# Retention attention block with adaptive layer norm and top-2 mixture of experts

A Trainium2 kernel in raw Bass, and a series of changes to it. Each change is traced through the code, then its result is given.

The kernel walks over four batches of 512 tokens, overlapping the projections and retention of one batch with the group norm, output projection and routing of the batch before. Five engine queues are ordered only by explicit semaphores, and the PSUM banks are handed round by two rings, `front` and `tail`, whose `full` and `drained` counts pair each fill with its reader. Pool scatters the routed token rows into `routed` in DRAM, grouped by expert. After the batch loop every engine runs a tail that finishes the last batch while the first `EARLY` expert tiles are already computed. Loops over the remaining tiles follow, and Pool adds each tile's result into the output with an accumulating indirect DMA.

## The inputs

The reference program's inputs, by name, type and shape:

~~~text
L0_attn_x: float32 [4, 512, 256]
L0_attn_wq: float32 [256, 256]
L0_attn_bq: float32 [256]
L0_attn_wk: float32 [256, 256]
L0_attn_bk: float32 [256]
L0_attn_wv: float32 [256, 256]
L0_attn_bv: float32 [256]
L0_attn_wg: float32 [256, 256]
L0_attn_bg: float32 [256]
L0_attn_wo: float32 [256, 256]
L0_attn_bo: float32 [256]
L0_attn_gn_w: float32 [256]
L0_attn_gn_b: float32 [256]
L0_attn_gamma: float32 [16]
L0_ffn_gate_kernel: float32 [256, 8]
L0_ffn_w0_kernel: float32 [8, 256, 512]
L0_ffn_w1_kernel: float32 [8, 256, 512]
L0_ffn_wo_kernel: float32 [8, 512, 256]
L0_c: float32 [4, 256]
L0_wmod: float32 [256, 1536]
~~~

## The kernel

This version passes the check below. Parts that the changes do not touch are left out, as marked.

~~~python
from contextlib import ExitStack
import concourse.bass as bass
from concourse import mybir
F32 = mybir.dt.float32
F32R = mybir.dt.float32r
I32 = mybir.dt.int32
U32 = mybir.dt.uint32
ALU = mybir.AluOpType
ACT = mybir.ActivationFunctionType
AX = mybir.AxisListType
P = 128
B, S, D = 4, 512, 256
H, DH = 16, 16
FT = D // P
HPT = H // FT
NC = S // P
NTOK = B * S
E, F = 8, 512
KF = F // P
TOPK = 2
EPS = 1e-5
COMB, TOK, GB, ROW = D, D + E, D + E + 1, D + E + 1 + D
META = ROW - D
REGION = NTOK + P
PAD_ROW = E * REGION
N_TILES = (NTOK * TOPK + E * (P - 1)) // P
EARLY = 9
assert EARLY <= -(-((B - 2) * S * TOPK - E * (P - 1)) // P)
WE = FT * F * 2 + KF * D
CH = 64
NCH = S // CH
PAIRS = 4
SETS = 2
# ... lines 34 to 56 left out
LATER = ("h2T0", "h2T1", "logits", "rank")
class Ring:
# ... lines 59 to 66 left out
    def drain_of(self, i):
        w = self.who[i]
        return self.drained[w], self.who[:i + 1].count(w)
    def drains(self, b, name):
        return self.drain_of(self.place[b, name])
    def free(self, b, name, back=None):
        i = self.place[b, name] - (back or len(self.banks))
        return self.drain_of(i) if i >= 0 else None
def adaln_block(nc, x, wq, bq, wk, bk, wv, bv, wg, bg, wo, bo, gn_w, gn_b, gamma,
                gate_k, w0, w1, wo_e, c, wmod, out):
    ctx = ExitStack()
    with ctx:
        offset = {}
        def sb(name, shape, dt=F32):
            offset[name] = nc.sbuf_base
            return ctx.enter_context(nc.sbuf_tensor(name, shape, dt))
        def sem(name):
            return ctx.enter_context(nc.semaphore(name))
        ctx.enter_context(nc.allow_non_contiguous_dma(reason="small vectors"))
        routed = nc.dram_tensor("routed", [PAD_ROW + P, ROW], F32, kind="Internal").ap()
        gb_dram = nc.dram_tensor("gb_dram", [B, D], F32, kind="Internal").ap()
        gsc_dram = nc.dram_tensor("gsc_dram", [B, 3 * D], F32, kind="Internal").ap()
# ... lines 89 to 175 left out
        ps = [ctx.enter_context(nc.psum_tensor(f"ps{i}", [P, 512], F32)) for i in range(8)]
# ... lines 177 to 211 left out
        SMALL, CONSTS = 16 * 9, 12
        SCATTERS = 16 * TOPK * NC
# ... lines 214 to 218 left out
        def run_steps(eng, step, first=0):
            loops = (N_TILES - 1 - EARLY) // 4
            for i in range(first, EARLY):
                step(i, i)
            eng.wait_ge(tab_ready, 4)
            with eng.Fori(0, loops) as j:
                loop_loads[0] = 2 * j
# ... lines 226 to 252 left out
        def wait(eng, pair):
            if pair is not None:
                eng.wait_ge(pair[0], pair[1])
# ... lines 256 to 263 left out
        def _(sp):
# ... lines 265 to 291 left out
            def store_x(b, done_sem):
                wait(sp, tail.drains(b, "wo23"))
                sp.dma_start(out_v[b], xs[:, b * NC:(b + 1) * NC, :]).then_inc(done_sem, 16)
            def fill_gb(b):
# ... lines 296 to 316 left out
            def load_rows(i, s):
                r = sp.value_load(table(i)[0:1, 0, bass.ds(i, 1)], min_val=0, max_val=PAD_ROW)
                sp.wait_ge(row_used, i + 1)
                sp.dma_start(rows[s % 2], routed[bass.ds(r, P), :]).then_inc(row_in[s % 2], 16)
            sp.wait_ge(tab_ready, 2)
            sp.wait_ge(scattered, SCATTERS * (B - 2))
            for i in range(EARLY):
# ... lines 324 to 331 left out
                if i == 7:
# ... lines 333 to 335 left out
                    for e in range(E):
                        r = sp.value_load(padi[0:1, e:e + 1], min_val=0, max_val=PAD_ROW - P)
                        sp.dma_start(routed[bass.ds(r, P), :], tmpl).then_inc(pad_out, 16)
            sp.wait_ge(tab_ready, 4)
            sp.wait_ge(tmpl_out, 16)
            sp.wait_ge(pad_out, 16 * E)
# ... lines 342 to 353 left out
        def _(pool):
# ... lines 355 to 392 left out
            def group_power(b):
                wait(pool, tail.drains(b, "gn"))
                g.tensor_tensor(grs[:, :], gve[:, :], mhalf[:, 0:FT], ALU.pow).then_inc(grstd, 1)
            def decay_q(b, ft):
                if b == 0 and ft == 0:
                    pool.wait_ge(setup_done, 1)
                pool.wait_ge(qt_ready, FT * b + ft + 1)
                g.tensor_tensor(qd[:, ft, :].rearrange("p (c n) -> p c n", c=NCH),
                                qT[:, ft, :].rearrange("p (c n) -> p c n", c=NCH),
                                qdec[:, ft, 0:CH].unsqueeze(1).broadcast_to([P, NCH, CH]),
                                ALU.mult).then_inc(qd_ready, 1)
# ... lines 404 to 412 left out
            def scale_wo(b):
                if b:
                    pool.wait_ge(tail.full, tail.filled(b - 1, "wo23"))
                pool.wait_ge(ga_in[b % 2], 16 * (b // 2 + 1))
                g.tensor_tensor(wob[:, :, :], wo_s[:, :, :], ga_bc[:, b % 2:b % 2 + 1, :].broadcast_to([P, FT, D]),
                                ALU.mult).then_inc(wob_ready, 1)
            def add_bias(b):
# ... lines 420 to 423 left out
                pool.wait_ge(xn_ready, NC * b + NC)
                pool.wait_ge(bog_ready, b + 1)
                g.tensor_tensor(xb, xb, bog.broadcast_to([P, NC, D]), ALU.add).then_inc(x1_ready, 1)
            def scatter(b, tiles):
                if 0 in tiles:
                    settle(pool, [(idx_ready, b + 1), (row_ready, b + 1), (gb_rows, 16 * NC * (b + 1)),
                                  (h2_ready, b + 1)], pool_passed)
                for t in tiles:
                    for k in range(TOPK):
                        g.indirect_dma_start(routed, bass.IndirectOffsetOnAxis(ap=idx[:, k, t:t + 1], axis=0),
                                             h2[:, t, :], None).then_inc(scattered, 16)
            pool.sem_inc(added_ok, 4)
            pool.wait_ge(const_ready, CONSTS)
            first_scale(0)
            for b in range(B):
                p = b - 1
                if p >= 0:
                    group_power(p)
                    pool.wait_ge(gn_ab, p + 1)
                decay_q(b, 0)
                decay_q(b, 1)
                if p >= 1:
                    scatter(p - 1, range(NC))
                if p >= 0:
                    second_scale(p)
                if b == 0:
                    for later in range(1, B):
                        first_scale(later)
                    pool.wait_ge(wo_in, 16 * 2)
                scale_wo(b)
                add_bias(b)
                if p >= 0:
                    modulate(p)
            group_power(B - 1)
            scatter(B - 2, range(NC))
            second_scale(B - 1)
            def weights_lo(i, s):
# ... lines 461 to 464 left out
            def add_rows(i, s, first=False):
                if not first:
                    pool.wait_ge(added, 16 * i)
                    pool.sem_inc(added_ok, 1)
                settle(pool, [(y_done, i + 3)], pool_passed)
                g.indirect_dma_start(out, bass.IndirectOffsetOnAxis(
                    ap=meta[s % 4][:, TOK - D:TOK - D + 1].bitcast(I32), axis=0), ey[s % 2], None,
                    compute_op=ALU.add).then_inc(added, 16)
                if not (isinstance(i, int) and not EARLY <= i + 3 < N_TILES):
                    weights_lo(i + 3, s + 3)
            pool.wait_ge(x2_out, 16 * (B - 1))
            pool.wait_ge(prod_ready, FT * B)
            g.memset(tmpl, 0.0).then_inc(tmpl_zero, 1)
            pool.wait_ge(tmpl_zero, 1)
            g.iota(tmpl[:, TOK:TOK + 1].bitcast(I32), [[0, 1]], base=NTOK, channel_multiplier=1).then_inc(tmpl_ready, 1)
            for i in range(EARLY):
                add_rows(i, i, first=i == 0)
                if i == 2:
                    modulate(B - 1)
                if i in (2, 3):
                    scatter(B - 1, (2 * i - 4, 2 * i - 3))
                if i == EARLY - 4:
                    pool.wait_ge(tab_ready, 4)
            pool.wait_ge(x2_last, 16)
            loops = (N_TILES - 3 - EARLY) // 4
            with pool.Fori(0, loops) as j:
                for s in range(EARLY, EARLY + 4):
                    add_rows(4 * j + s, s)
            for i in range(EARLY + 4 * loops, N_TILES):
                add_rows(i, i)
        @block.scalar
        def _(act):
            a = nc.scalar
            act.wait_ge(c_in, 16)
            a.activation(c_t, c_s, ACT.Silu).then_inc(silu_c, 1)
            act.dma_start(bq_s[:, :], col(bq)).then_inc(bq_in, 16)
            for s, v in ((bk_s, bk), (bg_s, bg), (gnw_s, gn_w), (gnb_s, gn_b)):
                act.dma_start(s[:, :], col(v)).then_inc(small_in, 16)
            act.dma_start(bv_bc[:, :], bv.partition_broadcast(P)).then_inc(small_in, 16)
# ... lines 504 to 508 left out
            def normed(b):
                act.wait_ge(shift1, b + 1)
                if b:
                    act.wait_ge(tail.full, tail.filled(b - 1, "stO"))
                for t in range(NC):
                    i = NC * b + t
                    a.activation(xn[:, t, :], tile_of_x(i), ACT.Identity, scale=rs1[:, i:i + 1],
                                 bias=nmr1[:, i:i + 1]).then_inc(xn_ready, 1)
# ... lines 517 to 522 left out
            def queries(b):
                for ft in range(FT):
# ... lines 525 to 530 left out
                    last.then_inc(front.drained["act"], 1)
            def keys(b, ft):
                act.wait_ge(front.full, front.filled(b, f"k{ft}"))
                a.activation(kT[:, ft, :], front.bank(b, f"k{ft}")[:, :], ACT.Identity,
                             bias=bk_s[:, ft:ft + 1]).then_inc(front.drained["act"], 1)
            def gate(b, ft):
                act.wait_ge(front.full, front.filled(b, f"g{ft}"))
                a.activation(z[:, ft, :], front.bank(b, f"g{ft}")[:, :], ACT.Silu,
                             bias=bg_s[:, ft:ft + 1]).then_inc(front.drained["act"], 1)
            def group_normed(b):
                act.wait_ge(gn_ab, b + 1)
                for ft in range(FT):
                    for r in range(2):
                        a.activation(ro[:, ft, :].rearrange("p (t r n) -> p t r n", r=2, n=CH)[:, :, r, :],
                                     ret_of(r, ft), ACT.Identity, scale=gA[:, ft:ft + 1],
                                     bias=gB[:, ft:ft + 1]).then_inc(ro_ready, 1)
            def h2_features(b, tiles=range(FT)):
                for ft in tiles:
                    act.wait_ge(tail.full, tail.filled(b, f"h2T{ft}"))
                    a.activation(h2T[b][:, ft, :], tail_bank(b, f"h2T{ft}")[:, :], ACT.Identity,
                                 scale=cb1T[:, ft, b:b + 1], bias=sbT[:, ft, b:b + 1]).then_inc(tail.drained["act"], 1)
            def second_normed(b):
                act.wait_ge(shift2, b + 1)
                if b:
                    act.wait_ge(scattered, SCATTERS * b)
                for t in range(NC):
                    a.activation(h2[:, t, 0:D], tile_of_x(NC * b + t), ACT.Identity, scale=rs2[:, t:t + 1],
                                 bias=nmr2[:, t:t + 1]).then_inc(h2n_ready, 1)
            def top_tanh(b):
                act.wait_ge(vd_ready, b + 1)
                a.activation(vt[:, :], vd[:, :], ACT.Tanh, scale=0.5).then_inc(vt_ready, 1)
            normed(0)
            act.wait_ge(modT_ready, 2)
            features(0)
            act.wait_ge(par_ready, 3)
            for b in range(B):
                p, final = b - 1, b == B - 1
                queries(b)
                if b == 0:
                    act.wait_ge(small_in, SMALL)
                if p >= 0:
                    group_normed(p)
                keys(b, 0)
                keys(b, 1)
                gate(b, 0)
                if not final:
                    gate(b, 1)
                if p >= 0:
                    second_normed(p)
                if not final:
                    normed(b + 1)
                if p >= 0:
                    if p == 0:
                        act.wait_ge(mod2_ready, 2)
                    h2_features(p)
                if not final:
                    features(b + 1)
                if p >= 0:
                    top_tanh(p)
            b = B - 1
            gate(b, 1)
            act.sem_inc(it_act, 1)
            def turn_back(i, s):
                act.wait_ge(it_full, i + 3)
                act.wait_ge(dn_full, i + 1)
                a.copy(eit[s % 2], ps[5][:, :].rearrange("p (k n) -> p k n", k=KF)).then_inc(it_act, 1)
            def silu_part(i, s):
                act.wait_ge(up0_full, i + 1)
                act.wait_ge(in_done, i + 1)
                a.activation(eth[s % 2], up_ps[s % 2][0][:, :], ACT.Silu).then_inc(silu_done, 1)
            def weights_hi(i, s, which):
                if isinstance(i, int) and i == EARLY:
                    act.wait_ge(tab_ready, 4)
                    act.wait_ge(we_in, 16 * 3 * E)
                e = act.value_load(table(i)[0:1, 1, bass.ds(i, 1)], min_val=0, max_val=E - 1)
                if not (isinstance(i, int) and i == EARLY):
                    settle(act, [((up0_full, up1_full)[which], i)], act_passed)
                a.copy(w_hi[which], expert_up(e, which)).then_inc(w_hi_ready[which], 1)
            def act_step(i, s, between=None):
                if not (isinstance(i, int) and not 0 <= i - 1 < N_TILES):
                    turn_back(i - 1, s - 1)
# ... lines 612 to 628 left out
        def _(dve):
# ... lines 630 to 636 left out
                def wait(self):
                    dve.wait_ge(self.s, self.k)
# ... lines 639 to 720 left out
            def rows_v(b, n, t0):
                dve.wait_ge(front.full, front.filled(b, n))
                for t in range(2):
                    ins = v.tensor_tensor(heads(vx[:, t0 + t, :], H // 2),
                                          front.bank(b, n)[:, t * D:(t + 1) * D]
                                          .rearrange("p (j q d) -> p j q d", q=2, d=DH),
                                          bv_bc[:, :].rearrange("p (j q d) -> p j q d", q=2, d=DH), ALU.add)
                    if t:
                        ins.then_inc(front.drained["dve"], 1)
                    else:
                        fr.inc(ins)
            def rows_k(b):
                for n, c0 in (("kd01", 0), ("kd23", 2)):
                    dve.wait_ge(front.full, front.filled(b, n))
                    v.tensor_tensor(kd[:, c0:c0 + 2, :].rearrange("p c (h d) -> p c h d", d=DH),
                                    front.bank(b, n)[:, :].rearrange("p (c h d) -> p c h d", c=2, d=DH),
                                    kdec[:, :].unsqueeze(1).unsqueeze(3).broadcast_to([P, 2, H, DH]),
                                    ALU.mult).then_inc(front.drained["dve"], 1)
            def states(b):
                dve.wait_ge(qd_ready, FT * b + FT)
                for r, n in enumerate(("stE", "stO")):
                    dve.wait_ge(tail.full, tail.filled(b, n))
                    for ft in range(FT):
# ... lines 744 to 750 left out
                        else:
                            ins.then_inc(st_masked, 1)
                wait(dve, tail.drains(b, "stO"))
                dve.wait_ge(st_masked, 2 * b + 2)
                flat = [t[:, :, :, :].rearrange("p f d c -> p (f d c)") for t in (state, gch, stm)]
# ... lines 756 to 765 left out
            def group_stats(b):
                dve.wait_ge(pv_done, SETS * b + SETS)
                for ft in range(FT):
                    for r in range(2):
                        tl.inc(v.bn_stats(gst[:, ft, r, :], ret[r][:, ft * NC * CH:(ft + 1) * NC * CH]))
                tl.wait()
                tl.inc(v.bn_aggr(gmv[:, 0, :], gst[:, 0, :, :]))
                v.bn_aggr(gmv[:, 1, :], gst[:, 1, :, :]).then_inc(gn_stat, 1)
            def group_center(b):
                dve.wait_ge(gn_full, b + 1)
                gb_ = tail.bank(b, "gn")
                tl.link(v.tensor_copy(gav[:, :, :], gb_[:, 0:2 * FT].rearrange("p (k m) -> p k m", k=FT)))
                tl.link(v.tensor_tensor(gd[:, :], gmv[:, :, 0], gav[:, :, 0], ALU.subtract))
                v.tensor_tensor(gd2[:, :], gd[:, :], gd[:, :], ALU.mult).then_inc(gn_dev, 1)
            def group_variance(b):
                dve.wait_ge(tail.full, tail.filled(b, "gn"))
                v.scalar_tensor_tensor(out=gve[:, :], in0=tail.bank(b, "gn")[:, 8:8 + FT], scalar=EPS,
                                       in1=gav[:, :, 1], op0=ALU.add, op1=ALU.add).then_inc(tail.drained["dve"], 1)
            def group_scale(b):
                dve.wait_ge(grstd, b + 1)
                tl.link(v.tensor_tensor(gA[:, :], grs[:, :], gnw_s[:, :], ALU.mult))
                tl.link(v.tensor_tensor(gt[:, :], gav[:, :, 0], gA[:, :], ALU.mult))
                v.tensor_tensor(gB[:, :], gnb_s[:, :], gt[:, :], ALU.subtract).then_inc(gn_ab, 1)
            def gated(b):
                wait(dve, front.drains(b, f"g{FT - 1}"))
                for ft in range(FT):
                    dve.wait_ge(ro_ready, 2 * FT * b + 2 * ft + 2)
                    v.tensor_tensor(ro[:, ft, :], ro[:, ft, :],
                                    z[:, ft, :],
                                    ALU.mult).then_inc(prod_ready, 1)
            def attention_out(b):
                dve.wait_ge(x1_ready, b + 1)
                for n, t0 in (("wo01", 0), ("wo23", 2)):
                    dve.wait_ge(tail.full, tail.filled(b, n))
                    att = tail.bank(b, n)[:, :].rearrange("p (t d) -> p t d", t=2)
                    xv = xs[:, NC * b + t0:NC * b + t0 + 2, :]
                    v.tensor_tensor(xv, xv, att, ALU.add).then_inc(tail.drained["dve"], 1)
                    wait(dve, tail.drains(b, n))
                    for t in range(t0, t0 + 2):
                        tl.inc(v.bn_stats(st2[:, t, :], tile_of_x(NC * b + t)))
                norm_moments(tl, st2, mv2, ve2[:, :], nm2[:, :], ve2_ready)
# ... lines 807 to 810 left out
            def choose_top(b):
                wait(dve, tail.drains(b, "logits"))
                for t in range(NC):
                    tl.inc(v.max(mx[:, t, :], lg[:, t, :]))
# ... lines 815 to 839 left out
            def places(b):
                dve.wait_ge(tail.full, tail.filled(b, "rank"))
                rk = tail_bank(b, "rank")
                for t in range(NC):
                    tl.link(v.tensor_tensor(carry[:, t + 1, :], carry[:, t, :],
                                            rk[:, 64 + E * t:64 + E * t + E], ALU.add))
                v.tensor_tensor(pos[:, :, :], rk[:, 0:NC * E].rearrange("p (t e) -> p t e", e=E),
                                carry[:, 0:NC, :], ALU.add).then_inc(tail.drained["dve"], 1)
            def rows_of_tokens(b):
                wait(dve, tail.drains(b, "rank"))
                dve.wait_ge(row_ready, b + 1)
                tl.link(v.tensor_tensor(pos[:, :, :], pos[:, :, :], ebase[:, :].unsqueeze(1).broadcast_to([P, NC, E]), ALU.add))
                for k in range(TOPK):
                    tl.inc(v.tensor_tensor(posk[:, k, :, :], oh[:, k, :, :], pos[:, :, :], ALU.mult))
                tl.wait()
                tl.link(v.tensor_reduce(posf[:, :, :], posk[:, :, :, :], AX.X, ALU.add))
                v.tensor_copy(idx[:, :, :], posf[:, :, :]).then_inc(idx_ready, 1)
                tl.link(v.tensor_copy(carry[:, 0, :], carry[:, NC, :]))
            def tiles_of_experts(rnd):
                if rnd:
                    tb.link(v.tensor_tensor(padr[:, :], carry[0:1, 0, :], ebase[0:1, :], ALU.add))
                    v.tensor_copy(padi[:, :], padr[:, :]).then_inc(pad_ready, 1)
                else:
                    tb.link(v.tensor_copy(carry_early[:, :], carry[:, 0, :]))
                    tb.link(v.memset(done[:, :], 0.0))
                    v.tensor_scalar(base0[:, :], ecol[:, :], float(REGION), float(-PAD_ROW), ALU.mult, ALU.add)\
                        .then_inc(pad_early, 1)
# ... lines 867 to 871 left out
            def tiles_before(rnd):
                table_full(rnd, 1, "counts")
                ins = v.tensor_scalar(cnti[:, :], table_ps(rnd, "counts")[0:E, 0:1], float(P - 1) * rnd, None, ALU.add)
                if rnd:
                    tb.link(ins)
                else:
                    ins.then_inc(tail.drained["dve"], 1)
                    wait(dve, tail.drains(B - 1, "counts"))
                tb.link(v.tensor_scalar(cnti[:, :], cnti[:, :], 7, None, ALU.logical_shift_right))
                tb.link(v.tensor_copy(tlf[:, :], cnti[:, :]))
                v.tensor_tensor(tls[:, :], tlf[:, :], done[:, :], ALU.subtract).then_inc(tls_ready, 1)
            def tile_columns(rnd):
# ... lines 884 to 888 left out
                else:
                    ins.then_inc(tail.drained["dve"], 1)
                    wait(dve, tail.drains(B - 1, "firsts"))
                tb.inc(v.tensor_tensor(enc[:, :], stc[:, :], tls[:, :], ALU.add))
                tb.link(v.scalar_tensor_tensor(out=bas[:, :], in0=stc[:, :], scalar=float(-P), in1=base0[:, :],
# ... lines 894 to 906 left out
            def table_rows(rnd):
                table_full(rnd, 3, "fold")
                if rnd:
                    tb.link(v.tensor_copy(tabi[1][:, :, 0:EARLY], tabi[0][:, :, 0:EARLY]))
                lo, hi = (EARLY, N_TILES) if rnd else (0, EARLY)
                src = table_ps(rnd, "fold")
                v.tensor_scalar(tabi[rnd][:, 0, lo:hi], src[0:1, 128 + lo:128 + hi], float(PAD_ROW), None,
                                ALU.add).then_inc(tab_ready, 1)
                ins = v.tensor_copy(tabi[rnd][:, 1, lo:hi], src[0:1, 128 + N_TILES + lo:128 + N_TILES + hi])
                if rnd:
                    ins.then_inc(tab_ready, 1)
                else:
                    ins.then_inc(tail.drained["dve"], 1)
                    wait(dve, tail.drains(B - 1, "fold"))
                    dve.sem_inc(tab_ready, 1)
                dve.wait_ge(tab_ready, 2 * rnd + 2)
            for b in range(B):
                p, last = b - 1, b == B - 1
                if p >= 0:
                    group_stats(p)
                    group_center(p)
                    if p >= 1:
                        places(p - 1)
                    group_variance(p)
                    group_scale(p)
                    if p >= 1:
                        rows_of_tokens(p - 1)
                    if last:
                        tiles_of_experts(0)
                    gated(p)
                rows_v(b, "v01", 0)
                rows_k(b)
                if p >= 0:
                    attention_out(p)
                if last:
                    tiles_before(0)
                rows_v(b, "v23", 2)
                fr.wait()
                if b == 0:
                    first_stats(1)
                states(b)
                if last:
                    tile_columns(0)
                if b == 0:
                    first_stats(2)
                masks(b, 0)
                if last:
                    table_rows(0)
                if b == 0:
                    first_stats(3)
                masks(b, 1)
                if p >= 0:
                    take_logits(p)
                    choose_top(p)
                    choose_places(p)
                    choose_weights(p)
            def take_rows(i, s):
                dve.wait_ge(rt_full, i + 1)
                turned = ps[4][:, 0:D].rearrange("p (k n) -> p k n", k=FT)
                if early(i):
                    v.tensor_copy(rT[s % 2], turned).then_inc(rt_dve, 1)
                else:
                    v.tensor_copy(rT_hi[s % 2], turned).then_inc(rt_hi, 1)
                    dve.wait_ge(rt_hi, i + (1 - EARLY))
                    v.tensor_tensor(rT_lo[s % 2], turned, rT_hi[s % 2].bitcast(F32), ALU.subtract).then_inc(rt_dve, 1)
                dve.wait_ge(added_ok, i + 1)
                v.tensor_copy(meta[s % 4][:, :].bitcast(I32), rows[s % 2][:, D:ROW].bitcast(I32)).then_inc(row_used, 1)
            def hidden(i, s):
                dve.wait_ge(up1_full, i + 1)
                dve.wait_ge(silu_done, i + 1)
                dve.wait_ge(it_full, i + 1)
                v.tensor_tensor(ein[s % 2], eth[s % 2], up_ps[s % 2][1][:, :], ALU.mult).then_inc(in_done, 1)
# ... lines 979 to 986 left out
                e = dve.value_load(table(i)[0:1, 1, bass.ds(i, 1)], min_val=0, max_val=E - 1)
                dve.wait_ge(w_hi_ready[0], i + (1 - EARLY))
                v.tensor_tensor(w_lo[0], expert_up(e, 0), w_hi[0].bitcast(F32), ALU.subtract)\
                    .then_inc(w_lo_ready[0], 1)
            def dve_step(i, s, hidden_made=False):
                const = isinstance(i, int)
                if not hidden_made and not (const and not 0 <= i - 1 < N_TILES):
                    hidden(i - 1, s - 1)
                if not (const and not 0 <= i - 2 < N_TILES):
                    weighted(i - 2, s - 2)
                if not (const and not 0 <= i + 1 < N_TILES):
                    take_rows(i + 1, s + 1)
                if not (const and not EARLY <= i + 1 < N_TILES):
                    weights_lo(i + 1, s + 1)
            b = B - 1
            dve.sem_inc(row_used, 2)
            dve.sem_inc(in_done, 2)
            dve.sem_inc(y_done, 2)
            group_stats(b)
            group_center(b)
            take_rows(0, 0)
            places(b - 1)
            group_variance(b)
            group_scale(b)
            rows_of_tokens(b - 1)
            take_rows(1, 1)
            gated(b)
            hidden(0, 0)
            attention_out(b)
            take_rows(2, 2)
            hidden(1, 1)
            for i in range(2, 8):
                dve_step(i, i, hidden_made=i == 2)
                if i == 3:
                    take_logits(b)
                    choose_top(b)
                    choose_places(b)
                    choose_weights(b)
                elif i == 4:
                    places(b)
                    rows_of_tokens(b)
                    tiles_of_experts(1)
                elif i == 5:
# ... lines 1030 to 1036 left out
        def _(pe):
# ... lines 1038 to 1055 left out
            def turn_x(b):
                for ft in range(FT):
# ... lines 1058 to 1063 left out
                    last.then_inc(front.full, 1)
            def project(b, w, s, ft):
                n = f"{w}{ft}"
                wait(pe, front.free(b, n))
                for k in range(FT):
                    last = mm(front.bank(b, n)[:, :], s[:, k, ft * P:(ft + 1) * P], hT[:, k, :],
                              start=k == 0, stop=k == FT - 1)
                last.then_inc(front.full, 1)
            def rows_k(b):
                wait(pe, front.drains(b, "k1"))
                for n, c0 in (("kd01", 0), ("kd23", 2)):
                    wait(pe, front.free(b, n))
                    for c in range(2):
                        for ft in range(FT):
                            last = tr(front.bank(b, n)[:, c * D + ft * P:c * D + (ft + 1) * P],
                                      kT[:, ft, (c0 + c) * P:(c0 + c + 1) * P], ident[:, :])
                    last.then_inc(front.full, 1)
            def rows_v(b, n, t0):
                wait(pe, front.free(b, n))
                for t in range(2):
                    for k in range(FT):
                        last = mm(front.bank(b, n)[:, t * D:(t + 1) * D], hT[:, k, (t0 + t) * P:(t0 + t + 1) * P],
                                  wv_s[:, k, :], start=k == 0, stop=k == FT - 1)
                last.then_inc(front.full, 1)
            def state_parts(b):
                wait(pe, front.drains(b, "kd23"))
                wait(pe, front.drains(b, "v23"))
                for n in ("stE", "stO"):
                    wait(pe, tail_free(b, n))
# ... lines 1093 to 1118 left out
            def from_states(b):
                pe.wait_ge(qd_ready, FT * b + FT)
                pe.wait_ge(state_ready, b + 1)
                pe.wait_ge(ro_ready, 2 * FT * b)
                for c in range(1, NCH):
                    r, t = c % 2, c // 2
# ... lines 1125 to 1130 left out
            def values(b, u):
                wait(pe, front.drains(b, f"s{u}{PAIRS - 1}"))
                for t in range(2):
                    for i in range(FT):
# ... lines 1135 to 1146 left out
            def average(b):
                pe.wait_ge(gn_stat, b + 1)
                wait(pe, tail_free(b, "gn"))
                mm(tail.bank(b, "gn")[:, 0:2 * FT], blkavg[:, :], gmv[:, :, :].rearrange("p k m -> p (k m)"),
                   start=True, stop=True).then_inc(gn_full, 1)
            def average_dev(b):
                pe.wait_ge(gn_dev, b + 1)
                mm(tail.bank(b, "gn")[:, 8:8 + FT], blkavg[:, :], gd2[:, :], start=True, stop=True)\
                    .then_inc(tail.full, 1)
            def out_rows(b):
                pe.wait_ge(wob_ready, b + 1)
                pe.wait_ge(prod_ready, FT * b + FT)
                for n, t0 in (("wo01", 0), ("wo23", 2)):
                    wait(pe, tail_free(b, n))
                    for t in range(2):
                        for k in range(FT):
                            last = mm(tail.bank(b, n)[:, t * D:(t + 1) * D], ro[:, k, (t0 + t) * P:(t0 + t + 1) * P],
                                      wob[:, k, :], start=k == 0, stop=k == FT - 1)
                    last.then_inc(tail.full, 1)
            def turn_h2(b, tiles=range(FT)):
                pe.wait_ge(h2n_ready, NC * b + NC)
                for ft in tiles:
                    n = f"h2T{ft}"
                    wait(pe, tail_free(b, n))
                    for t in range(NC):
                        last = tr(tail_bank(b, n)[:, t * P:(t + 1) * P], h2[:, t, ft * P:(ft + 1) * P], ident[:, :])
                    last.then_inc(tail.full, 1)
            def router(b):
                wait(pe, tail_free(b, "logits"))
                wait(pe, tail.drains(b, "h2T1"))
                for t in range(NC):
                    for k in range(FT):
                        last = mm(tail_bank(b, "logits")[:, t * E:(t + 1) * E], h2T[b][:, k, t * P:(t + 1) * P],
                                  gate_s[:, k, :], start=k == 0, stop=k == FT - 1)
                last.then_inc(tail.full, 1)
            def rank(b):
                wait(pe, tail_free(b, "rank"))
                pe.wait_ge(msk_ready, b + 1)
                mv = msk[:, :, :].rearrange("p t e -> p (t e)")
                mm(tail_bank(b, "rank")[:, 0:NC * E], tri[:, :], mv, start=True, stop=True)
                mm(tail_bank(b, "rank")[:, 64:64 + NC * E], ones[:, :], mv, start=True, stop=True).then_inc(tail.full, 1)
            def counts(rnd):
                if rnd:
                    pe.wait_ge(pad_ready, 1)
                    dst, full = table_ps(1, "counts"), table_pe
                else:
                    pe.wait_ge(pad_early, 1)
                    wait(pe, tail_free(B - 1, "counts"))
                    dst, full = table_ps(0, "counts"), tail.full
                rows_so_far = carry[:, 0, :] if rnd else carry_early[:, :]
                mm(dst[0:E, 0:1], rows_so_far, ident[:, 0:1], start=True, stop=True).then_inc(full, 1)
# ... lines 1198 to 1205 left out
            def fold(rnd):
                pe.wait_ge(tls_ready, 2 * rnd + 2)
                if rnd:
                    dst, full = table_ps(1, "fold"), table_pe
                else:
                    wait(pe, tail_free(B - 1, "fold"))
                    dst, full = table_ps(0, "fold"), tail.full
                mm(dst[0:1, 128:128 + 2 * N_TILES], ones[0:E, 0:1], tab[:, :, :].rearrange("e a n -> e (a n)"),
                   start=True, stop=True).then_inc(full, 1)
            def turn_rows(i, s):
                pe.wait_ge(row_in[s % 2], 16 * row_loads(i, s))
                if not (isinstance(i, int) and i < 1):
                    pe.wait_ge(rt_dve, i)
                for k in range(FT):
                    last = tr(ps[4][:, k * P:(k + 1) * P], rows[s % 2][:, k * P:(k + 1) * P], ident[:, :])
                last.then_inc(rt_full, 1)
            turn_x(0)
            for k in range(FT):
                for m in range(4):
                    last = mm(ps[6][32 * m:32 * m + 32, 0:D], siluT[:, k, :],
                              wmod_s[:, k, 2 * D + m * D:2 * D + (m + 1) * D],
                              start=k == 0, stop=k == FT - 1, skip_group_check=True)
            mod_columns(2, 3)
            mod_columns(3, 4).then_inc(setup_pe, 1)
            pe.wait_ge(w_in, 16 * 4)
            for b in range(B):
                p, final = b - 1, b == B - 1
                wait(pe, front.drains(b, "hT1"))
                project(b, "q", wq_s, 0)
                if b == 0:
                    pe.wait_ge(mod2_ready, 2)
                if p >= 1:
                    rank(p - 1)
                if p >= 0:
                    average(p)
                project(b, "q", wq_s, 1)
                if p >= 0:
                    average_dev(p)
                project(b, "k", wk_s, 0)
                project(b, "k", wk_s, 1)
                rows_v(b, "v01", 0)
                rows_k(b)
                if p >= 0:
                    out_rows(p)
                if final:
                    counts(0)
                rows_v(b, "v23", 2)
                project(b, "g", wg_s, 0)
                if b == 0:
                    pe.wait_ge(setup_done, 1)
                    pe.wait_ge(wo_in, 16 * 2)
                state_parts(b)
                if not final:
                    project(b, "g", wg_s, 1)
                scores(b, 0, range(PAIRS))
                if final:
                    firsts(0)
                from_states(b)
                if final:
                    fold(0)
                if p >= 0:
                    turn_h2(p)
                scores(b, 1, (0, 1))
                scores(b, 1, (2, 3))
                if p >= 0:
                    router(p)
                values(b, 0)
                if not final:
                    turn_x(b + 1)
                values(b, 1)
            def weights(e, o, n):
                return we[:, bass.ds(e, 1), o:o + n].rearrange("p a n -> p (a n)")
            def up_early(i, s, e, which, done):
                for k in range(FT):
                    last = mm(up_ps[s % 2][which][:, :], rT[s % 2][:, k, :],
                              weights(e, (which * FT + k) * F, F), start=k == 0, stop=k == FT - 1)
                last.then_inc(done, 1)
            def up(i, s, which, done):
                dst = up_ps[s % 2][which][:, :]
                pe.wait_ge(w_hi_ready[which], i + (1 - EARLY))
                for k in range(FT):
                    mm(dst, rT_hi[s % 2][:, k, :], w_hi[which][:, k * F:(k + 1) * F], start=k == 0, stop=False)
                    mm(dst, rT_lo[s % 2][:, k, :], w_hi[which][:, k * F:(k + 1) * F], start=False, stop=False)
                pe.wait_ge(w_lo_ready[which], i + (1 - EARLY))
                for k in range(FT):
                    last = mm(dst, rT_hi[s % 2][:, k, :], w_lo[which][:, k * F:(k + 1) * F],
                              start=False, stop=k == FT - 1)
                last.then_inc(done, 1)
# ... lines 1294 to 1307 left out
            def upward(i, s, e, which, full):
                if early(i):
                    up_early(i, s, e, which, full)
                else:
                    up(i, s, which, full)
            def pe_step(i, s, between=None, before_second=None, before_down=None):
                e = None
                const = isinstance(i, int)
                here = not (const and i >= N_TILES)
                before = not (const and not 0 <= i - 1 < N_TILES)
                if here:
                    if early(i):
                        e = pe.value_load(table(i)[0:1, 1, bass.ds(i, 1)], min_val=0, max_val=E - 1)
                    pe.wait_ge(rt_dve, i + 1)
                    pe.wait_ge(in_done, i + 1)
                    upward(i, s, e, 0, up0_full)
                if between is not None:
                    between()
                if before:
                    turn_hidden(i - 1, s - 1)
                if not (const and i + 1 >= N_TILES):
                    turn_rows(i + 1, s + 1)
                if before_second is not None:
                    before_second()
                if here:
                    upward(i, s, e, 1, up1_full)
                if before_down is not None:
                    before_down()
                if before:
                    down(i - 1, s - 1)
            b = B - 1
            pe.wait_ge(we_in, 16 * 3 * E)
            pe.sem_inc(it_full, 2)
            pe.sem_inc(dn_full, 2)
            project(b, "g", wg_s, 1)
            average(b)
            rank(b - 1)
            pe.wait_ge(tab_ready, 2)
            wait(pe, front.drains(b, f"s1{PAIRS - 1}"))
            turn_rows(0, 0)
            average_dev(b)
            pe_step(0, 0)
            pe.wait_ge(ro_ready, 2 * FT * B)
            def banks_drained():
                wait(pe, front.drains(b, "g1"))
            pe_step(1, 1, between=banks_drained, before_second=lambda: out_rows(b),
                    before_down=lambda: wait(pe, tail.drains(b, "wo23")))
            pe_step(2, 2)
            pe_step(3, 3, between=lambda: turn_h2(b, [0]), before_second=lambda: turn_h2(b, [1]),
                    before_down=lambda: router(b))
            pe_step(4, 4, between=lambda: rank(b))
            pe_step(5, 5, before_down=lambda: counts(1))
            pe_step(6, 6, between=lambda: firsts(1))
            pe_step(7, 7, between=lambda: fold(1))
            run_steps(pe, pe_step, first=8)
_INS = ["attn_x", "attn_wq", "attn_bq", "attn_wk", "attn_bk", "attn_wv", "attn_bv", "attn_wg", "attn_bg", "attn_wo",
        "attn_bo", "attn_gn_w", "attn_gn_b", "attn_gamma", "ffn_gate_kernel", "ffn_w0_kernel", "ffn_w1_kernel",
        "ffn_wo_kernel", "c", "wmod"]
def kernel(**inputs):
    import numpy as _np
    import concourse.bacc as _bacc
    from concourse import mybir as _mybir
    from concourse.bass_utils import run_bass_kernel_spmd as _run
    nc = _bacc.Bacc("TRN2", target_bir_lowering=False, num_devices=1)
    arrays, args = {}, []
    for name in _INS:
        a = _np.ascontiguousarray(inputs[f"L0_{name}"])
        arrays[f"in_{name}_dram"] = a
        args.append(nc.dram_tensor(f"in_{name}_dram", a.shape, _mybir.dt.from_np(a.dtype), kind="ExternalInput").ap())
    o = nc.dram_tensor("out_0_dram", [NTOK + P, D], F32, kind="ExternalOutput").ap()
# ... lines 1378 to 1381 left out
~~~

## The check

Each version is built for the chip and then run in the instruction-level simulator with its race detector on. The run must end, and the outputs must be finite and agree with the reference within bounds. A version can fail by a data race (a PSUM bank conflict among them), a semaphore race, a deadlock, NaN or inf, wrong values, a read of memory that it has not written, or a refusal by the build. The simulator fills memory that was never written with NaN and refuses most reads of bytes that still belong to an earlier tile.

## Change 1, to the kernel above

~~~diff
--- before.py
+++ after.py
@@ -481,8 +481,8 @@
                 add_rows(i, i, first=i == 0)
                 if i == 2:
                     modulate(B - 1)
-                if i in (2, 3):
-                    scatter(B - 1, (2 * i - 4, 2 * i - 3))
+                if i in (4, 5):
+                    scatter(B - 1, (2 * i - 8, 2 * i - 7))
                 if i == EARLY - 4:
                     pool.wait_ge(tab_ready, 4)
             pool.wait_ge(x2_last, 16)
@@ -568,16 +568,15 @@
                 queries(b)
                 if b == 0:
                     act.wait_ge(small_in, SMALL)
+                keys(b, 0)
                 if p >= 0:
                     group_normed(p)
-                keys(b, 0)
                 keys(b, 1)
+                if p >= 0:
+                    second_normed(p)
                 gate(b, 0)
                 if not final:
                     gate(b, 1)
-                if p >= 0:
-                    second_normed(p)
-                if not final:
                     normed(b + 1)
                 if p >= 0:
                     if p == 0:
@@ -928,18 +927,18 @@
                     if p >= 1:
                         places(p - 1)
                     group_variance(p)
-                    group_scale(p)
                     if p >= 1:
                         rows_of_tokens(p - 1)
                     if last:
                         tiles_of_experts(0)
+                    group_scale(p)
                     gated(p)
                 rows_v(b, "v01", 0)
-                rows_k(b)
                 if p >= 0:
                     attention_out(p)
                 if last:
                     tiles_before(0)
+                rows_k(b)
                 rows_v(b, "v23", 2)
                 fr.wait()
                 if b == 0:
@@ -1002,13 +1001,13 @@
             dve.sem_inc(row_used, 2)
             dve.sem_inc(in_done, 2)
             dve.sem_inc(y_done, 2)
+            take_rows(0, 0)
             group_stats(b)
             group_center(b)
-            take_rows(0, 0)
             places(b - 1)
             group_variance(b)
+            rows_of_tokens(b - 1)
             group_scale(b)
-            rows_of_tokens(b - 1)
             take_rows(1, 1)
             gated(b)
             hidden(0, 0)
@@ -1234,21 +1233,21 @@
                 project(b, "q", wq_s, 0)
                 if b == 0:
                     pe.wait_ge(mod2_ready, 2)
+                project(b, "q", wq_s, 1)
                 if p >= 1:
                     rank(p - 1)
                 if p >= 0:
                     average(p)
-                project(b, "q", wq_s, 1)
+                project(b, "k", wk_s, 0)
                 if p >= 0:
                     average_dev(p)
-                project(b, "k", wk_s, 0)
                 project(b, "k", wk_s, 1)
                 rows_v(b, "v01", 0)
-                rows_k(b)
                 if p >= 0:
                     out_rows(p)
                 if final:
                     counts(0)
+                rows_k(b)
                 rows_v(b, "v23", 2)
                 project(b, "g", wg_s, 0)
                 if b == 0:
@@ -1272,6 +1271,10 @@
                 values(b, 0)
                 if not final:
                     turn_x(b + 1)
+                else:
+                    pe.wait_ge(tab_ready, 2)
+                    wait(pe, front.drains(b, f"s1{PAIRS - 1}"))
+                    turn_rows(0, 0)
                 values(b, 1)
             def weights(e, o, n):
                 return we[:, bass.ds(e, 1), o:o + n].rearrange("p a n -> p (a n)")
@@ -1340,23 +1343,18 @@
             pe.sem_inc(it_full, 2)
             pe.sem_inc(dn_full, 2)
             project(b, "g", wg_s, 1)
+            rank(b - 1)
             average(b)
-            rank(b - 1)
-            pe.wait_ge(tab_ready, 2)
-            wait(pe, front.drains(b, f"s1{PAIRS - 1}"))
-            turn_rows(0, 0)
-            average_dev(b)
-            pe_step(0, 0)
-            pe.wait_ge(ro_ready, 2 * FT * B)
+            pe_step(0, 0, before_second=lambda: average_dev(b))
+            out_rows(b)
             def banks_drained():
                 wait(pe, front.drains(b, "g1"))
-            pe_step(1, 1, between=banks_drained, before_second=lambda: out_rows(b),
-                    before_down=lambda: wait(pe, tail.drains(b, "wo23")))
+            pe_step(1, 1, between=banks_drained, before_down=lambda: wait(pe, tail.drains(b, "wo23")))
             pe_step(2, 2)
             pe_step(3, 3, between=lambda: turn_h2(b, [0]), before_second=lambda: turn_h2(b, [1]),
                     before_down=lambda: router(b))
             pe_step(4, 4, between=lambda: rank(b))
-            pe_step(5, 5, before_down=lambda: counts(1))
+            pe_step(5, 5, between=lambda: counts(1))
             pe_step(6, 6, between=lambda: firsts(1))
             pe_step(7, 7, between=lambda: fold(1))
             run_steps(pe, pe_step, first=8)
~~~

The change reorders batch-loop and tail work on the four engine queues, moves `turn_rows(0, 0)` ahead of `values(b, 1)` in the last batch, and drops the tail's `ro_ready` wait. Two things are to be checked: whether `ps[4]` is free and its row load can complete when `turn_rows(0, 0)` runs there, and whether `out_rows(b)` orders `group_normed`'s reads before `pe_step(1, 1)` reuses their banks.

`turn_rows(0, 0)` keeps both of its waits, `tab_ready` 2 and the drain of s13, and `values(b, 1)` opens with that same drain. The kernel above, given as correct, issues it behind `project(b, "g", wg_s, 1)` without awaiting g1's drain, and ahead of `average_dev(b)`, on which `group_normed(b)` depends. So `ps[4]` is neither g1's bank nor a `ret` bank. Of the tail fills, only the logits of `router(p)` can still be open at the new place; the drain awaited there is a `front` one, which points to `ps[4]` being a `front` bank. The load waits for `scattered` 256, batches 0 and 1, and for `row_used` 1, seeded by `dve.sem_inc(row_used, 2)`. The vector queue first needs `values(b, 1)` in `group_stats(b)`, at `pv_done` 8, behind that seed and behind `take_rows(0, 0)`. No circle forms.

`group_normed` adds 4 to `ro_ready` per batch, 16 in all. `out_rows(b)` waits for `prod_ready` 8, whose last increment comes from `gated(b)` at `ft` 1, itself behind `ro_ready` 16. It now precedes `pe_step(1, 1)`, so the deleted wait is implied. What `gated(b)` needs, `turn_rows(1, 1)` and `average_dev(b)`, is issued earlier, inside `pe_step(0, 0)`.

Verdict: it passes the check.

Result: the version passed the check.

## Change 2, on top of change 1

~~~diff
--- before.py
+++ after.py
@@ -439,7 +439,6 @@
                 p = b - 1
                 if p >= 0:
                     group_power(p)
-                    pool.wait_ge(gn_ab, p + 1)
                 decay_q(b, 0)
                 decay_q(b, 1)
                 if p >= 1:
~~~

The change removes Pool's wait on `gn_ab` between `group_power(p)` and `decay_q(b, 0)` in the batch loop. Two things are to be checked: whether the remaining waits order `from_states(p)`'s reads of `qd` before `decay_q(b, 0)` overwrites it, and whether `group_scale(p)` has read `grs` before the next `group_power` writes it.

`decay_q(b, 0)` follows `group_power(p)` on Pool, and that function opens with `wait(pool, tail.drains(b, "gn"))` for batch p. The drain is the increment of `group_variance(p)`, which waits for `tail.full` from `average_dev(p)`. On the tensor queue `average_dev(p)` is issued in batch b, after all of batch p, `from_states(p)` included. The Trainium skill's page "TensorE: Matmul & The Clock Gate" states that matmuls complete in program order. The wait that remains therefore already covers every read of the old `qd`.

`group_scale(p)` reads `grs` into `gA`, derives `gt` and `gB` from it, and raises `gn_ab` with `gB`. `group_normed(p)` awaits that count, `gated(p)` awaits its `ro_ready`, and `out_rows(p)` awaits `prod_ready` from `gated(p)`. `values(b, 1)` comes later on the tensor queue and brings `pv_done` to 2b + 2, which `group_stats(b)` needs. From there `group_center(b)`, `average_dev(b)` and `group_variance(b)` lead to the drain that the next `group_power` awaits. `grs` is rewritten only after its reader is done.

Verdict: it passes the check.

Result: the version passed the check.

## Change 3, on top of change 2

~~~diff
--- before.py
+++ after.py
@@ -576,6 +576,9 @@
                 gate(b, 0)
                 if not final:
                     gate(b, 1)
+                if p >= 0:
+                    second_normed(p)
+                if not final:
                     normed(b + 1)
                 if p >= 0:
                     if p == 0:
@@ -930,14 +933,13 @@
                         rows_of_tokens(p - 1)
                     if last:
                         tiles_of_experts(0)
-                    group_scale(p)
                     gated(p)
                 rows_v(b, "v01", 0)
+                rows_k(b)
                 if p >= 0:
                     attention_out(p)
                 if last:
                     tiles_before(0)
-                rows_k(b)
                 rows_v(b, "v23", 2)
                 fr.wait()
                 if b == 0:
~~~

The change adds a `second_normed(p)` call after the gates on the scalar engine, removes `group_scale(p)` from the vector engine's batch loop, and puts its `rows_k(b)` before `attention_out(p)`. Two things are to be checked: whether `gn_ab` still reaches the count that `group_normed(p)` awaits, and whether `h2` and `h2n_ready` stay in step with their readers given every `second_normed(p)` call.

`group_normed(b)` on ACT opens with `act.wait_ge(gn_ab, b + 1)`, and `gn_ab` is raised by the last operation of `group_scale`, once per call. The only call left stands in the vector tail, behind the whole batch loop. In batch 1, p is 0: ACT passes `queries(1)` and `keys(1, 0)` and parks in `group_normed(0)` with `gn_ab` 0 against 1. The vector engine goes on to `gated(0)`, which needs `ro_ready` 2. Only the four activations of `group_normed(0)` could supply that. The vector queue thus never reaches the tail call that would raise `gn_ab`, and the circle is closed. `out_rows(0)` likewise lacks `prod_ready` 2.

`second_normed(p)` now runs twice, adding 8 to `h2n_ready` per batch, while `turn_h2(p)` waits for `NC * b + NC`. After p = 0 the count is 8, so the `h2n_ready` wait of `turn_h2(1)` is met before its `h2` is written, and the repeated call could write `h2` while `turn_h2` reads it. This second fault is not reached, because both calls stand behind `group_normed(0)` on ACT.

Verdict: it deadlocks.

Result: the version deadlocked.

~~~text
DeadlockException: Deadlock detected!
simulate(): machine quiescent with 25 timeline(s) still parked — deadlock:
  core 0 I-1239: parked on SemWait { wait: SyncWait { sync_type: semaphore, id: 160, ant_name: Some("gn_ab"), wait_mode: sem_ge_imm, wait_value: Some(1), wait_reg: None }, receive_overhead_ns: 8 }
  core 0 I-1240: parked on DeviceAcquire { device: Engine { engine: Activation, component: WAIT_STAGE }, role: OTHER, parts: DeviceParts { mask: 65535, mode: 0 } }
  core 0 I-1241: parked on DeviceAcquire { device: Engine { engine: Activation, component: WAIT_STAGE }, role: OTHER, parts: DeviceParts { mask: 65535, mode: 0 } }
  core 0 I-1242: parked on DeviceAcquire { device: Engine { engine: Activation, component: WAIT_STAGE }, role: OTHER, parts: DeviceParts { mask: 65535, mode: 0 } }
[cut]
~~~

## Change 4, on top of change 2

~~~diff
--- before.py
+++ after.py
@@ -1000,13 +1000,13 @@
             dve.sem_inc(row_used, 2)
             dve.sem_inc(in_done, 2)
             dve.sem_inc(y_done, 2)
-            take_rows(0, 0)
             group_stats(b)
             group_center(b)
+            take_rows(0, 0)
             places(b - 1)
             group_variance(b)
+            group_scale(b)
             rows_of_tokens(b - 1)
-            group_scale(b)
             take_rows(1, 1)
             gated(b)
             hidden(0, 0)
@@ -1232,7 +1232,6 @@
                 project(b, "q", wq_s, 0)
                 if b == 0:
                     pe.wait_ge(mod2_ready, 2)
-                project(b, "q", wq_s, 1)
                 if p >= 1:
                     rank(p - 1)
                 if p >= 0:
~~~

The change moves `take_rows(0, 0)` after `group_center(b)` and `group_scale(b)` before `rows_of_tokens(b - 1)` in the vector tail, and deletes a `project(b, "q", wq_s, 1)` call from the tensor engine's batch loop. Two things are to be checked: whether the vector tail's waits remain satisfiable against `pe_step(0, 0)`, and whether every `front` bank, `q1` included, is filled as `front.full` counts it.

In the vector tail `group_stats(b)` waits for `pv_done` 8, from `values(b, 1)`, and `group_center(b)` for `gn_full` 4, from `average(b)`. Both precede `pe_step(0, 0)` on the tensor queue, which needs `rt_dve` 1. `take_rows(0, 0)` supplies it from a `turn_rows(0, 0)` issued before `values(b, 1)`. `group_scale(b)` needs `grstd` 4 from `group_power(B - 1)`, which stands ahead of `scatter(B - 2, range(NC))`, so `rows_of_tokens(b - 1)` may follow it. The tail has no circle.

The deleted line was the only call that fills q1. In batch 0 `turn_x(0)` adds two to `front.full`, one per `ft`, and `project(b, "q", wq_s, 0)` a third; q1 was the fourth. Now `project(b, "k", wk_s, 0)` supplies the fourth, from a different bank. `queries(0)` loops over both `ft` and drains one bank per trip, so count 4 releases its q1 trip. That trip reads the bank set aside for q1, which no projection has filled. The read meets uninitialised PSUM in the first batch.

Verdict: it reads memory that it has not written, or goes out of bounds.

Result: the version read memory that it had not written, or went out of bounds.

~~~text
RuntimeError: Attempt to read data for psum tensor ps5 (id: 6) accessed memory that's partially uninitialized
~~~
